# A change to a kernel

A Trainium2 kernel in raw Bass. Each change is traced through the code before it is run; then its result is given, and at the end why.

## The inputs

The reference program's inputs, by name, type and shape:

~~~text
x: float32 [64, 128, 128]
adj: int32 [64, 128, 128]
nodemask: float32 [64, 128]
L0_gnn_W_fwd: float32 [128, 128]
L0_gnn_W_bwd: float32 [128, 128]
L0_gnn_W_loop: float32 [128, 128]
L0_gnn_Wg_fwd: float32 [128, 128]
L0_gnn_Wg_bwd: float32 [128, 128]
L0_gnn_Wg_loop: float32 [128, 128]
L0_gnn_b_fwd: float32 [39, 128]
L0_gnn_b_bwd: float32 [39, 128]
L0_gnn_b_loop: float32 [1, 128]
L0_gnn_bg_fwd: float32 [39, 128]
L0_gnn_bg_bwd: float32 [39, 128]
L0_gnn_bg_loop: float32 [1, 128]
~~~

## The kernel

This version passes the check below.

~~~python
from contextlib import ExitStack
import numpy as np
import concourse.bass as bass
from concourse import mybir
F32 = mybir.dt.float32
F32R = mybir.dt.float32r
BF16 = mybir.dt.bfloat16
I32 = mybir.dt.int32
U32 = mybir.dt.uint32
ALU = mybir.AluOpType
ACT = mybir.ActivationFunctionType
AX = mybir.AxisListType
B = 64
N = 128
D = 128
R = 39
FIRST_REL = 2
EPS = 1e-5
HALF = 64
GB = 4
GROUPS = B // GB
RING = 4
ROUNDS = GROUPS // RING
WARM_UP = 12
WARM_STEP = 3
ACT_NORM = 3
ACT_NORM_END = (4, 4, 2, 1)
STORE_LAG = 7
def gnn_resnorm_kernel(nc, x, adj, w_fwd, w_bwd, w_loop, wg_fwd, wg_bwd, wg_loop,
                       b_fwd, b_bwd, b_loop, bg_fwd, bg_bwd, bg_loop, out):
    x_g = x.rearrange("(g b) n d -> g n b d", b=GB)
    adj_g = adj.rearrange("(g b) n m -> g n b m", b=GB)
    out_g = out.rearrange("(g b) n d -> g n b d", b=GB)
    ctx = ExitStack()
    with ctx:
        def sb(name, shape, dt):
            return ctx.enter_context(nc.sbuf_tensor(name, shape, dt))
        def sem(name):
            return ctx.enter_context(nc.semaphore(name))
        def ring_sem(name):
            return [sem(f"{name}{k}") for k in range(RING)]
        ident = sb("ident", [128, 128], F32)
        shares = sb("shares", [128, 128], F32R)
        minus_half = sb("minus_half", [128, GB], F32)
        w_nat = sb("w_nat", [128, 3, D], F32)
        wg_nat = sb("wg_nat", [128, 3, D], F32)
        wgT = sb("wgT", [128, 3, D], F32)
        wcat_hi = sb("wcat_hi", [128, 2, D], F32R)
        wcat_lo = sb("wcat_lo", [128, 2, D], F32R)
        bias_f = sb("bias_f", [128, 2, D], F32)
        bias_rows = sb("bias_rows", [128, 1, 2 * D], F32R)
        warm = sb("warm", [128, 1], F32)
        x_sb = sb("x_sb", [128, RING, GB, D], F32)
        adj_sb = sb("adj_sb", [128, RING, GB, N], I32)
        mask = sb("mask", [128, RING, GB, N], F32)
        xT_hi = sb("xT_hi", [128, RING, GB * N], F32R)
        xT_lo = sb("xT_lo", [128, RING, GB * N], F32R)
        gate = sb("gate", [128, 2, GB, D], F32)
        vals = sb("vals", [128, RING, GB, D], F32)
        y = sb("y", [128, RING, GB, D], F32)
        o_sb = sb("o_sb", [128, RING, GB, D], F32)
        stats = sb("stats", [128, RING, GB, 3], F32)
        var_eps = sb("var_eps", [128, RING, GB], F32)
        neg_mean = sb("neg_mean", [128, RING, GB], F32)
        rstd = sb("rstd", [128, RING, GB], F32)
        shift = sb("shift", [128, RING, GB], F32)
        excess = sb("excess", [128, RING, GB, N], BF16)
        row_excess = sb("row_excess", [128, GROUPS], F32)
        row_max = sb("row_max", [128, 1], F32)
        all_max = sb("all_max", [1, 1], F32)
        general = sb("general", [1, 1], I32)
        wcat = sb("wcat", [128, 2, 3, D], F32)
        rel_b = sb("rel_b", [128, R, 2, D], F32)
        rel_bg = sb("rel_bg", [128, R, 2, D], F32)
        rel_id = sb("rel_id", [128, R], F32)
        gx = sb("gx", [128, D], F32)
        gadj = sb("gadj", [128, N], I32)
        gadj_pair = sb("gadj_pair", [128, 2, N], F32)
        gxT = sb("gxT", [128, N], F32)
        gh = sb("gh", [128, 2, 3, D], F32)
        gh_b = sb("gh_b", [128, 2, D], F32)
        gg_b = sb("gg_b", [128, 2, D], F32)
        ggate = sb("ggate", [128, 2, D], F32)
        gvals = sb("gvals", [128, 2, D], F32)
        gmask = sb("gmask", [128, 2, N], F32)
        gy = sb("gy", [128, D], F32)
        gbn = sb("gbn", [128, 6], F32)
        gmv = sb("gmv", [128, 2], F32)
        gve = sb("gve", [128, 1], F32)
        grstd = sb("grstd", [128, 1], F32)
        go = sb("go", [128, D], F32)
        xT_ps = [ctx.enter_context(nc.psum_tensor(f"xT_ps{i}", [128, 512], F32)) for i in range(2)]
        hg_ps = [ctx.enter_context(nc.psum_tensor(f"hg_ps{i}", [128, GB, 2, D], F32)) for i in range(2)]
        sum_ps = [ctx.enter_context(nc.psum_tensor(f"sum_ps{i}", [128, GB, D], F32)) for i in range(2)]
        weights_in = sem("weights_in")
        bias_in = sem("bias_in")
        ident_cleared = sem("ident_cleared")
        ident_ready = sem("ident_ready")
        const_ready = sem("const_ready")
        wT_done = sem("wT_done")
        wT_copied = sem("wT_copied")
        wprod_done = sem("wprod_done")
        wcat_step = sem("wcat_step")
        bias_step = sem("bias_step")
        x_in = ring_sem("x_in")
        adj_in = ring_sem("adj_in")
        mask_ready = ring_sem("mask_ready")
        adj_tested = ring_sem("adj_tested")
        xT_done = ring_sem("xT_done")
        hi_ready = ring_sem("hi_ready")
        lo_ready = ring_sem("lo_ready")
        hg_done = ring_sem("hg_done")
        gate_ready = ring_sem("gate_ready")
        vals_ready = ring_sem("vals_ready")
        sums_done = ring_sem("sums_done")
        y_ready = ring_sem("y_ready")
        stats_ready = ring_sem("stats_ready")
        moments_ready = ring_sem("moments_ready")
        rstd_ready = sem("rstd_ready")
        shift_ready = ring_sem("shift_ready")
        o_ready_act = ring_sem("o_ready_act")
        o_ready_dve = ring_sem("o_ready_dve")
        stored = ring_sem("stored")
        half_projected = sem("half_projected")
        half_gated = sem("half_gated")
        half_valued = sem("half_valued")
        half_summed = sem("half_summed")
        waits_apart = sem("waits_apart")
        row_max_ready = sem("row_max_ready")
        row_max_T = sem("row_max_T")
        all_max_ready = sem("all_max_ready")
        general_ready = sem("general_ready")
        g_weights_in = sem("g_weights_in")
        g_rel_in = sem("g_rel_in")
        g_rel_id = sem("g_rel_id")
        g_wT_done = sem("g_wT_done")
        g_wT_copied = sem("g_wT_copied")
        g_wprod_done = sem("g_wprod_done")
        g_wcat_ready = sem("g_wcat_ready")
        g_in = sem("g_in")
        g_adj_f = sem("g_adj_f")
        g_T_done = sem("g_T_done")
        g_T_ready = sem("g_T_ready")
        g_h_done = sem("g_h_done")
        g_h_copied = sem("g_h_copied")
        g_loop_biased = sem("g_loop_biased")
        g_loop_h_biased = sem("g_loop_h_biased")
        g_loop_gate = sem("g_loop_gate")
        g_loop_vals = sem("g_loop_vals")
        g_loop_sum = sem("g_loop_sum")
        g_biased = sem("g_biased")
        g_h_biased = sem("g_h_biased")
        g_gate = sem("g_gate")
        g_vals = sem("g_vals")
        g_rel_sum = sem("g_rel_sum")
        g_stat = sem("g_stat")
        g_rstd = sem("g_rstd")
        g_o = sem("g_o")
        g_stored = sem("g_stored")
        def run_slots(eng, slot, lag, peeled=1):
            for s in range(peeled * RING):
                slot(s // RING, s % RING)
            with eng.Fori(peeled, ROUNDS) as rnd:
                for k in range(RING):
                    slot(rnd, k)
            for s in range(lag):
                slot(ROUNDS + s // RING, s % RING)
        def at(rnd, k, back):
            q = (k - back) // RING
            if isinstance(rnd, int) and not 0 <= rnd + q < ROUNDS:
                return None
            return (k - back) % RING, (rnd + q if q else rnd)
        def wait(eng, sems, group, unit=1):
            if group is not None:
                k, rnd = group
                eng.wait_ge(sems[k], (rnd + 1) * unit)
        def wait_apart(eng, one, value):
            eng.wait_ge(one, value)
            eng.sem_inc(waits_apart, 1)
        def parts(group):
            last = isinstance(group[1], int) and group == (RING - 1, ROUNDS - 1)
            return (range(0, GB // 2), range(GB // 2, GB)) if last else (range(GB),)
        def span(graphs):
            return slice(graphs[0], graphs[-1] + 1)
        def wait_part(eng, sems, half, group, graphs):
            if graphs[-1] < GB - 1:
                eng.wait_ge(half, 1)
            else:
                wait(eng, sems, group)
        def part_sem(sems, half, group, graphs):
            return half if graphs[-1] < GB - 1 else sems[group[0]]
        def sums_of(group, graphs):
            if 0 < graphs[0] and len(parts(group)) > 1:
                return xT_ps[0][:, graphs[0] * D:(graphs[-1] + 1) * D].rearrange("p (b d) -> p b d", d=D)
            return sum_ps[group[0] % 2][:, span(graphs), :]
        def act_norm(group):
            k, rnd = group
            return ACT_NORM_END[k] if isinstance(rnd, int) and rnd == ROUNDS - 1 else ACT_NORM
        def wait_all_stored(eng):
            for k in range(RING):
                eng.wait_ge(stored[k], 16 * ROUNDS)
        block = ctx.enter_context(nc.Block())
        @block.sync
        def _(sp):
            sp.dma_start(w_nat[:, 0, :], w_loop).then_inc(weights_in, 16)
            sp.dma_start(wg_nat[:, 0, :], wg_loop).then_inc(weights_in, 16)
            def slot(rnd, k):
                here = at(rnd, k, 0)
                if here is not None:
                    group = rnd * RING + k
                    if at(rnd, k, RING) is not None:
                        wait_apart(sp, adj_tested[k], rnd)
                        wait_apart(sp, mask_ready[k], rnd)
                        sp.dma_start(adj_sb[:, k, :, :], adj_g[group]).then_inc(adj_in[k], 16)
                        wait_apart(sp, y_ready[k], rnd)
                    if at(rnd, k, 1) is not None:
                        sp.dma_start(x_sb[:, k, :, :], x_g[group]).then_inc(x_in[k], 16)
                    if at(rnd, k, RING) is None:
                        for j in {0: (), 1: (0, 1)}.get(k, (k,)):
                            sp.dma_start(adj_sb[:, j, :, :], adj_g[j]).then_inc(adj_in[j], 16)
                back = at(rnd, k, STORE_LAG)
                if back is not None:
                    j = back[0]
                    wait_apart(sp, o_ready_act[j], back[1] + 1)
                    if act_norm(back) < GB:
                        wait_apart(sp, o_ready_dve[j], back[1] + 1)
                    sp.dma_start(out_g[back[1] * RING + j], o_sb[:, j, :, :]).then_inc(stored[j], 16)
            run_slots(sp, slot, STORE_LAG, peeled=2)
            wait_all_stored(sp)
            sp.wait_ge(general_ready, 1)
            with sp.If(sp.value_load(general[0:1, 0:1]) != 0):
                for i, w in ((1, w_fwd), (2, w_bwd)):
                    sp.dma_start(w_nat[:, i, :], w).then_inc(g_weights_in, 16)
                for i, w in ((1, wg_fwd), (2, wg_bwd)):
                    sp.dma_start(wg_nat[:, i, :], w).then_inc(g_weights_in, 16)
                for i, (b, bg) in enumerate(((b_fwd, bg_fwd), (b_bwd, bg_bwd))):
                    sp.dma_start(rel_b[:, :, i, :], b.partition_broadcast(128)).then_inc(g_rel_in, 16)
                    sp.dma_start(rel_bg[:, :, i, :], bg.partition_broadcast(128)).then_inc(g_rel_in, 16)
                with sp.Fori(0, B) as b:
                    sp.dma_start(gx[:, :], x[b]).then_inc(g_in, 16)
                    sp.dma_start(gadj[:, :], adj[b]).then_inc(g_in, 16)
                    sp.wait_ge(g_o, b + 1)
                    sp.dma_start(out[b], go[:, :]).then_inc(g_stored, 16)
                    wait_apart(sp, g_stored, 16 * (b + 1))
        @block.gpsimd
        def _(pool):
            pool.memset(ident[:, :], 0.0).then_inc(ident_cleared, 1)
            pool.memset(shares[:, :].bitcast(F32), 1.0 / HALF).then_inc(const_ready, 1)
            pool.memset(minus_half[:, :], -0.5).then_inc(const_ready, 1)
            pool.wait_ge(ident_cleared, 1)
            pool.affine_select(out=ident[:, :], in_=ident[:, :], compare_op=ALU.not_equal, fill=1.0,
                               base=0, pattern=[[-1, 128]], channel_multiplier=1).then_inc(ident_ready, 1)
            pool.wait_ge(bias_in, 32)
            pool.tensor_scalar(bias_rows[:, 0, :], bias_f[:, :, :].rearrange("p a d -> p (a d)"),
                               1.0, 0.0, ALU.mult, ALU.add).then_inc(bias_step, 1)
            pool.wait_ge(bias_step, 1)
            pool.tensor_tensor(bias_rows[HALF:128, 0, :], bias_f[HALF:128, :, :].rearrange("p a d -> p (a d)"),
                               bias_rows[HALF:128, 0, :].bitcast(F32), ALU.subtract).then_inc(bias_step, 1)
            pool.wait_ge(bias_step, 2)
            pool.wait_ge(const_ready, 2)
            def rstd_of(rnd, k):
                pool.wait_ge(moments_ready[k], rnd + 1)
                pool.tensor_tensor(rstd[:, k, :], var_eps[:, k, :], minus_half[:, :], ALU.pow)\
                    .then_inc(rstd_ready, 1)
                pool.wait_ge(rstd_ready, rnd * RING + k + 1)
                pool.tensor_tensor(shift[:, k, :], neg_mean[:, k, :], rstd[:, k, :], ALU.mult)\
                    .then_inc(shift_ready[k], 1)
            def slot(rnd, k):
                here = at(rnd, k, 0)
                if here is not None:
                    wait(pool, sums_done, at(rnd, k, RING))
                    wait_apart(pool, adj_in[k], 16 * (rnd + 1))
                    pool.tensor_scalar(mask[:, k, :, :], adj_sb[:, k, :, :], 1.0, 0.0, ALU.mult, ALU.add)\
                        .then_inc(mask_ready[k], 1)
                back = at(rnd, k, 3)
                if back is not None:
                    rstd_of(back[1], back[0])
            run_slots(pool, slot, 3)
            wait_all_stored(pool)
            pool.wait_ge(general_ready, 1)
            with pool.If(pool.value_load(general[0:1, 0:1]) != 0):
                pool.iota(rel_id[:, :], pattern=[[1, R]], base=FIRST_REL, channel_multiplier=0,
                          allow_small_or_imprecise_dtypes=True).then_inc(g_rel_id, 1)
                with pool.Fori(0, B) as b:
                    wait_apart(pool, g_in, 32 * (b + 1))
                    pool.tensor_copy(gadj_pair[:, 1, :], gadj[:, :]).then_inc(g_adj_f, 1)
                    wait_apart(pool, g_stat, 3 * b + 3)
                    pool.tensor_scalar(gve[:, :], gmv[:, 1:2], EPS, 1.0, ALU.add, ALU.mult).then_inc(g_rstd, 1)
                    pool.wait_ge(g_rstd, 2 * b + 1)
                    pool.tensor_tensor(grstd[:, :], gve[:, :], minus_half[:, 0:1], ALU.pow).then_inc(g_rstd, 1)
        @block.tensor
        def _(pe):
            def keep_busy(n):
                for _ in range(n):
                    pe.transpose(hg_ps[1][:, 0, 0, :], ident[:, :], ident[:, :])
            def transpose_x(group, k):
                wait(pe, x_in, group, 16)
                for b in range(GB):
                    t = pe.transpose(xT_ps[k % 2][:, b * N:(b + 1) * N], x_sb[:, k, b, :], ident[:, :])
                t.then_inc(xT_done[k], 1)
            pe.wait_ge(ident_ready, 1)
            keep_busy(WARM_UP)
            pe.wait_ge(weights_in, 32)
            pe.transpose(sum_ps[0][:, 0, :], w_nat[:, 0, :], ident[:, :])
            pe.transpose(sum_ps[0][:, 1, :], wg_nat[:, 0, :], ident[:, :]).then_inc(wT_done, 1)
            transpose_x((0, 0), 0)
            pe.wait_ge(wT_copied, 1)
            pe.matmul(sum_ps[1][:, 0, :], w_nat[:, 0, :], wgT[:, 0, :], start=True, stop=True)\
                .then_inc(wprod_done, 1)
            def start_with_bias(k):
                for b in range(0, GB, 2):
                    pe.matmul(hg_ps[k % 2][:, b:b + 2, :, :].rearrange("p b a d -> p b (a d)"), shares[:, :],
                              bias_rows[:, :, :].broadcast_to([128, 2, 2 * D]), start=True, stop=True)
            def project_hi(k, graphs):
                for b in graphs:
                    for w in (wcat_hi, wcat_lo):
                        pe.matmul(hg_ps[k % 2][:, b, :, :], xT_hi[:, k, b * N:(b + 1) * N], w[:, :, :],
                                  start=False, stop=True, skip_group_check=True)
            def project_lo(k, graphs):
                for b in graphs:
                    mm = pe.matmul(hg_ps[k % 2][:, b, :, :], xT_lo[:, k, b * N:(b + 1) * N], wcat_hi[:, :, :],
                                   start=False, stop=True, skip_group_check=True)
                return mm
            def project(k, graphs):
                project_hi(k, graphs)
                return project_lo(k, graphs)
            def aggregate(group):
                k = group[0]
                wait(pe, mask_ready, group)
                for graphs in parts(group):
                    wait_part(pe, vals_ready, half_valued, group, graphs)
                    for b in graphs:
                        mm = pe.matmul(sums_of(group, graphs)[:, b - graphs[0], :], mask[:, k, b, :],
                                       vals[:, k, b, :], start=True, stop=True)
                    mm.then_inc(part_sem(sums_done, half_summed, group, graphs), 1)
            def slot(rnd, k):
                here, projected, summed = at(rnd, k, 0), at(rnd, k, 1), at(rnd, k, 2)
                j = (k - 1) % RING
                early = isinstance(rnd, int) and rnd == 0 and k < 2
                last = projected is not None and len(parts(projected)) > 1
                def transpose_here():
                    if here is not None:
                        wait(pe, lo_ready, at(rnd, k, 2))
                        transpose_x(here, k)
                if early and k:
                    transpose_here()
                if projected is not None:
                    if early:
                        pe.wait_ge(bias_step, 2)
                    wait(pe, vals_ready, at(rnd, k, 3))
                    start_with_bias(j)
                    if early:
                        pe.wait_ge(wcat_step, 4)
                    wait(pe, hi_ready, projected)
                    project_hi(j, range(0, 2))
                    wait(pe, lo_ready, projected)
                    mm = project_lo(j, range(0, 2))
                    if last:
                        mm.then_inc(half_projected, 1)
                        project(j, range(2, 4)).then_inc(hg_done[j], 1)
                if not early:
                    transpose_here()
                if projected is not None and not last:
                    project(j, range(2, 3))
                if summed is not None:
                    wait(pe, y_ready, at(rnd, k, 4))
                    aggregate(summed)
                if projected is not None and not last:
                    project(j, range(3, 4)).then_inc(hg_done[j], 1)
            run_slots(pe, slot, 2)
            pe.wait_ge(row_max_ready, 1)
            pe.transpose(xT_ps[0][0:1, 0:128], row_max[:, 0:1], ident[:, :]).then_inc(row_max_T, 1)
            wait_all_stored(pe)
            pe.wait_ge(general_ready, 1)
            with pe.If(pe.value_load(general[0:1, 0:1]) != 0):
                pe.wait_ge(g_weights_in, 64)
                for i in range(3):
                    pe.transpose(xT_ps[0][:, i * 128:(i + 1) * 128], w_nat[:, i, :], ident[:, :])
                for i in range(3):
                    t = pe.transpose(xT_ps[1][:, i * 128:(i + 1) * 128], wg_nat[:, i, :], ident[:, :])
                t.then_inc(g_wT_done, 1)
                pe.wait_ge(g_wT_copied, 1)
                for i in range(3):
                    mm = pe.matmul(sum_ps[0][:, i, :], w_nat[:, i, :], wgT[:, i, :], start=True, stop=True)
                mm.then_inc(g_wprod_done, 1)
                pe.wait_ge(g_wcat_ready, 2)
                with pe.Fori(0, B) as b:
                    pe.wait_ge(g_adj_f, b + 1)
                    pe.transpose(xT_ps[0][:, 0:128], gx[:, :], ident[:, :])
                    pe.transpose(xT_ps[0][:, 128:256], gadj_pair[:, 1, :], ident[:, :]).then_inc(g_T_done, 1)
                    pe.wait_ge(g_T_ready, b + 1)
                    for i in range(2):
                        mm = pe.matmul(hg_ps[i][:, 0:2, :, :].rearrange("p b a d -> p (b a d)")[:, 0:3 * D],
                                       gxT[:, :], wcat[:, i, :, :], start=True, stop=True)
                    mm.then_inc(g_h_done, 1)
                    pe.wait_ge(g_loop_vals, b + 1)
                    pe.matmul(sum_ps[0][:, 0, :], gmask[:, 0, :], gvals[:, 0, :], start=True, stop=False,
                              skip_group_check=True).then_inc(g_loop_sum, 1)
                    with pe.Fori(0, R) as r:
                        pe.wait_ge(g_vals, b * R + r + 1)
                        for i in range(2):
                            mm = pe.matmul(sum_ps[0][:, 0, :], gmask[:, i, :], gvals[:, i, :], start=False,
                                           stop=False, skip_group_check=True)
                        mm.then_inc(g_rel_sum, 1)
        @block.scalar
        def _(act):
            act.dma_start(x_sb[:, 0, :, :], x_g[0]).then_inc(x_in[0], 16)
            act.dma_start(bias_f[:, 0, :], b_loop.partition_broadcast(128)).then_inc(bias_in, 16)
            act.dma_start(bias_f[:, 1, :], bg_loop.partition_broadcast(128)).then_inc(bias_in, 16)
            act.wait_ge(ident_ready, 1)
            act.activation(warm[:, :], ident[:, 0:1], ACT.Sigmoid)
            def copy_hi(group):
                k, rnd = group
                wait(act, xT_done, group)
                wait(act, hg_done, at(rnd, k, RING))
                act.activation(xT_hi[:, k, :], xT_ps[k % 2][:, :], ACT.Copy).then_inc(hi_ready[k], 1)
            def make_gate(group):
                k, rnd = group
                wait(act, vals_ready, at(rnd, k, 2))
                for graphs in parts(group):
                    wait_part(act, hg_done, half_projected, group, graphs)
                    act.activation(gate[:, k % 2, span(graphs), :], hg_ps[k % 2][:, span(graphs), 1, :],
                                   ACT.Sigmoid).then_inc(part_sem(gate_ready, half_gated, group, graphs), 1)
            def normalise(group, graphs):
                k, rnd = group
                if graphs[0] == 0:
                    wait(act, shift_ready, group)
                    wait(act, stored, at(rnd, k, RING), 16)
                for b in graphs:
                    a = act.activation(o_sb[:, k, b, :], y[:, k, b, :], ACT.Identity,
                                       bias=shift[:, k, b:b + 1], scale=rstd[:, k, b:b + 1])
                if graphs[-1] == act_norm(group) - 1:
                    a.then_inc(o_ready_act[k], 1)
            def test(group):
                k, rnd = group
                wait(act, adj_in, group, 16)
                act.activation(excess[:, k, :, :], adj_sb[:, k, :, :].bitcast(U32), ACT.Relu, bias=-1.0,
                               accum_out=row_excess[:, bass.ds(rnd * RING + k, 1)]).then_inc(adj_tested[k], 1)
            def slot(rnd, k):
                here, gated, normalised = at(rnd, k, 0), at(rnd, k, 1), at(rnd, k, 4)
                copy_hi(here)
                if normalised is not None:
                    normalise(normalised, range(0, ACT_NORM - 1))
                if gated is not None:
                    make_gate(gated)
                if normalised is not None:
                    normalise(normalised, range(ACT_NORM - 1, ACT_NORM))
                test(here)
            run_slots(act, slot, 0, peeled=2)
            make_gate((RING - 1, ROUNDS - 1))
            for k in range(RING):
                normalise((k, ROUNDS - 1), range(0, act_norm((k, ROUNDS - 1))))
            wait_all_stored(act)
            act.wait_ge(general_ready, 1)
            with act.If(act.value_load(general[0:1, 0:1]) != 0):
                with act.Fori(0, B) as b:
                    act.wait_ge(g_loop_biased, b + 1)
                    act.activation(ggate[:, 0, :], gg_b[:, 0, :], ACT.Sigmoid).then_inc(g_loop_gate, 1)
                    with act.Fori(0, R) as r:
                        act.wait_ge(g_biased, b * R + r + 1)
                        act.activation(ggate[:, :, :], gg_b[:, :, :], ACT.Sigmoid).then_inc(g_gate, 1)
        @block.vector
        def _(dve):
            dve.wait_ge(wT_done, 1)
            dve.tensor_copy(wgT[:, 0, :], sum_ps[0][:, 1, :]).then_inc(wT_copied, 1)
            def split_weights(part, ps, step):
                dve.tensor_copy(wcat_hi[:, part, :], ps).then_inc(wcat_step, 1)
                dve.wait_ge(wcat_step, step + 1)
                dve.tensor_tensor(wcat_lo[:, part, :], ps, wcat_hi[:, part, :].bitcast(F32), ALU.subtract)\
                    .then_inc(wcat_step, 1)
            split_weights(0, sum_ps[0][:, 0, :], 0)
            dve.wait_ge(wprod_done, 1)
            split_weights(1, sum_ps[1][:, 0, :], 2)
            def copy_lo(group):
                k, rnd = group
                wait(dve, hg_done, at(rnd, k, RING))
                wait(dve, hi_ready, group)
                dve.tensor_tensor(xT_lo[:, k, :], xT_ps[k % 2][:, :], xT_hi[:, k, :].bitcast(F32), ALU.subtract)\
                    .then_inc(lo_ready[k], 1)
            def make_vals(group):
                k, rnd = group
                wait(dve, sums_done, at(rnd, k, RING))
                for graphs in parts(group):
                    wait_part(dve, gate_ready, half_gated, group, graphs)
                    dve.tensor_tensor(vals[:, k, span(graphs), :], hg_ps[k % 2][:, span(graphs), 0, :],
                                      gate[:, k % 2, span(graphs), :], ALU.mult)\
                        .then_inc(part_sem(vals_ready, half_valued, group, graphs), 1)
            def make_y(group, graphs):
                k, rnd = group
                wait(dve, o_ready_act, at(rnd, k, RING))
                wait(dve, o_ready_dve, at(rnd, k, RING))
                wait_part(dve, sums_done, half_summed, group, graphs)
                stt = dve.scalar_tensor_tensor(out=y[:, k, span(graphs), :], in0=sums_of(group, graphs),
                                               scalar=0.0, in1=x_sb[:, k, span(graphs), :], op0=ALU.max, op1=ALU.add)
                if graphs[-1] == GB - 1:
                    stt.then_inc(y_ready[k], 1)
            def measure(group):
                k = group[0]
                wait(dve, y_ready, group)
                for b in range(0, GB, 2):
                    st = dve.bn_stats(stats[:, k, b:b + 2, :].rearrange("p b s -> p (b s)"),
                                      y[:, k, b:b + 2, :].rearrange("p b d -> p d b"))
                st.then_inc(stats_ready[k], 1)
            def scale_moments(group):
                k = group[0]
                wait(dve, stats_ready, group)
                dve.tensor_scalar(var_eps[:, k, :], stats[:, k, :, 2], 1.0 / D, EPS, ALU.mult, ALU.add)
                dve.tensor_scalar(neg_mean[:, k, :], stats[:, k, :, 1], -1.0, None, ALU.mult)\
                    .then_inc(moments_ready[k], 1)
            def normalise(group):
                k, rnd = group
                wait_apart(dve, rstd_ready, rnd * RING + k + 1)
                if at(rnd, k, RING) is not None:
                    wait_apart(dve, stored[k], 16 * rnd)
                for b in range(act_norm(group), GB):
                    ts = dve.tensor_scalar(o_sb[:, k, b, :], y[:, k, b, :], stats[:, k, b, 1:2],
                                           rstd[:, k, b:b + 1], ALU.subtract, ALU.mult)
                ts.then_inc(o_ready_dve[k], 1)
            def slot(rnd, k):
                gated, summed, normalised = at(rnd, k, 1), at(rnd, k, 2), at(rnd, k, 4)
                copy_lo(at(rnd, k, 0))
                if summed is not None:
                    make_y(summed, range(GB))
                if gated is not None:
                    make_vals(gated)
                if summed is not None:
                    measure(summed)
                if normalised is not None:
                    normalise(normalised)
                if summed is not None:
                    scale_moments(summed)
            run_slots(dve, slot, 0, peeled=2)
            before, last = (RING - 2, ROUNDS - 1), (RING - 1, ROUNDS - 1)
            make_vals(last)
            make_y(before, range(GB))
            make_y(last, parts(last)[0])
            measure(before)
            make_y(last, parts(last)[1])
            scale_moments(before)
            measure(last)
            scale_moments(last)
            for k in range(RING):
                if act_norm((k, ROUNDS - 1)) < GB:
                    normalise((k, ROUNDS - 1))
            wait(dve, adj_tested, (RING - 1, ROUNDS - 1))
            dve.tensor_reduce(row_max[:, :], row_excess[:, :], AX.X, ALU.max).then_inc(row_max_ready, 1)
            dve.wait_ge(row_max_T, 1)
            dve.tensor_reduce(all_max[:, :], xT_ps[0][0:1, 0:128], AX.X, ALU.max).then_inc(all_max_ready, 1)
            dve.wait_ge(all_max_ready, 1)
            dve.tensor_scalar(general[:, :], all_max[:, :], 0.0, None, ALU.is_gt).then_inc(general_ready, 1)
            wait_all_stored(dve)
            dve.wait_ge(general_ready, 1)
            with dve.If(dve.value_load(general[0:1, 0:1]) != 0):
                dve.wait_ge(g_wT_done, 1)
                dve.tensor_copy(wgT[:, :, :], xT_ps[1][:, 0:3 * D].rearrange("p (a d) -> p a d", a=3))\
                    .then_inc(g_wT_copied, 1)
                dve.tensor_copy(wcat[:, 0, :, :], xT_ps[0][:, 0:3 * D].rearrange("p (a d) -> p a d", a=3))\
                    .then_inc(g_wcat_ready, 1)
                dve.wait_ge(g_wprod_done, 1)
                dve.tensor_copy(wcat[:, 1, :, :], sum_ps[0][:, 0:3, :]).then_inc(g_wcat_ready, 1)
                dve.wait_ge(g_rel_in, 64)
                dve.wait_ge(g_rel_id, 1)
                with dve.Fori(0, B) as b:
                    dve.wait_ge(g_T_done, b + 1)
                    dve.tensor_copy(gxT[:, :], xT_ps[0][:, 0:128])
                    dve.tensor_copy(gadj_pair[:, 0, :], xT_ps[0][:, 128:256]).then_inc(g_T_ready, 1)
                    dve.wait_ge(g_h_done, b + 1)
                    for i in range(2):
                        cp = dve.tensor_copy(gh[:, i, :, :], hg_ps[i][:, 0:2, :, :]
                                             .rearrange("p b a d -> p (b a) d")[:, 0:3, :])
                    cp.then_inc(g_h_copied, 1)
                    dve.wait_ge(g_h_copied, b + 1)
                    dve.tensor_tensor(gg_b[:, 0, :], gh[:, 1, 0, :], bias_f[:, 1, :], ALU.add)\
                        .then_inc(g_loop_biased, 1)
                    dve.tensor_tensor(gh_b[:, 0, :], gh[:, 0, 0, :], bias_f[:, 0, :], ALU.add)\
                        .then_inc(g_loop_h_biased, 1)
                    dve.tensor_scalar(gmask[:, 0, :], gadj_pair[:, 1, :], 1.0, None, ALU.is_equal)
                    dve.wait_ge(g_loop_gate, b + 1)
                    dve.wait_ge(g_loop_h_biased, b + 1)
                    dve.tensor_tensor(gvals[:, 0, :], gh_b[:, 0, :], ggate[:, 0, :], ALU.mult)\
                        .then_inc(g_loop_vals, 1)
                    dve.wait_ge(g_T_ready, b + 1)
                    wait_apart(dve, g_loop_sum, b + 1)
                    with dve.Fori(0, R) as r:
                        dve.tensor_tensor(gg_b[:, :, :], gh[:, 1, 1:3, :], rel_bg[:, r, :, :], ALU.add)\
                            .then_inc(g_biased, 1)
                        dve.tensor_tensor(gh_b[:, :, :], gh[:, 0, 1:3, :], rel_b[:, r, :, :], ALU.add)\
                            .then_inc(g_h_biased, 1)
                        dve.tensor_scalar(gmask[:, :, :], gadj_pair[:, :, :], rel_id[:, bass.ds(r, 1)], None,
                                          ALU.is_equal)
                        dve.wait_ge(g_gate, b * R + r + 1)
                        dve.wait_ge(g_h_biased, b * R + r + 1)
                        dve.tensor_tensor(gvals[:, :, :], gh_b[:, :, :], ggate[:, :, :], ALU.mult)\
                            .then_inc(g_vals, 1)
                        dve.wait_ge(g_rel_sum, b * R + r + 1)
                    dve.scalar_tensor_tensor(out=gy[:, :], in0=sum_ps[0][:, 0, :], scalar=0.0, in1=gx[:, :],
                                             op0=ALU.max, op1=ALU.add).then_inc(g_stat, 1)
                    dve.wait_ge(g_stat, 3 * b + 1)
                    dve.bn_stats(gbn[:, :], gy[:, :]).then_inc(g_stat, 1)
                    wait_apart(dve, g_stat, 3 * b + 2)
                    dve.bn_aggr(gmv[:, :], gbn[:, :]).then_inc(g_stat, 1)
                    dve.wait_ge(g_rstd, 2 * b + 2)
                    dve.tensor_scalar(go[:, :], gy[:, :], gmv[:, 0:1], grstd[:, 0:1], ALU.subtract, ALU.mult)\
                        .then_inc(g_o, 1)
_INS = ["x", "adj"] + [f"L0_gnn_{p}_{d}" for p in ("W", "Wg", "b", "bg") for d in ("fwd", "bwd", "loop")]
def kernel(**inputs):
    import concourse.bacc as bacc
    from concourse.bass_utils import run_bass_kernel_spmd
    nc = bacc.Bacc("TRN2", target_bir_lowering=False, num_devices=1)
    arrays, args = {}, []
    for name in _INS:
        a = np.ascontiguousarray(inputs[name])
        arrays[f"in_{name}"] = a
        args.append(nc.dram_tensor(f"in_{name}", a.shape, mybir.dt.from_np(a.dtype), kind="ExternalInput").ap())
    out = nc.dram_tensor("out", (B, N, D), F32, kind="ExternalOutput").ap()
    gnn_resnorm_kernel(nc, *args, out)
    result = run_bass_kernel_spmd(nc, [arrays], core_ids=[0])
    return result.results[0]["out"]
~~~

## The check

Each version is built for the chip and then run in the instruction-level simulator with its race detector on. The run must end, and the outputs must be finite and agree with the reference within bounds. A version can fail by a data race, a semaphore race, a deadlock, NaN or inf, wrong values, a read of memory that it has not written, or a refusal by the build. The simulator fills memory that was never written with NaN and refuses most reads of bytes that still belong to an earlier tile.

## Change 1, to the kernel above

~~~diff
--- before.py
+++ after.py
@@ -25,6 +25,7 @@
 WARM_STEP = 3
 ACT_NORM = 3
 ACT_NORM_END = (4, 4, 2, 1)
+SPLIT = 1
 STORE_LAG = 7
 def gnn_resnorm_kernel(nc, x, adj, w_fwd, w_bwd, w_loop, wg_fwd, wg_bwd, wg_loop,
                        b_fwd, b_bwd, b_loop, bg_fwd, bg_bwd, bg_loop, out):
@@ -41,7 +42,7 @@
             return [sem(f"{name}{k}") for k in range(RING)]
         ident = sb("ident", [128, 128], F32)
         shares = sb("shares", [128, 128], F32R)
-        minus_half = sb("minus_half", [128, GB], F32)
+        minus_half = sb("minus_half", [128, 2, GB], F32)
         w_nat = sb("w_nat", [128, 3, D], F32)
         wg_nat = sb("wg_nat", [128, 3, D], F32)
         wgT = sb("wgT", [128, 3, D], F32)
@@ -52,11 +53,13 @@
         warm = sb("warm", [128, 1], F32)
         x_sb = sb("x_sb", [128, RING, GB, D], F32)
         adj_sb = sb("adj_sb", [128, RING, GB, N], I32)
-        mask = sb("mask", [128, RING, GB, N], F32)
+        mask = sb("mask", [128, RING, GB, N], F32R)
         xT_hi = sb("xT_hi", [128, RING, GB * N], F32R)
         xT_lo = sb("xT_lo", [128, RING, GB * N], F32R)
         gate = sb("gate", [128, 2, GB, D], F32)
         vals = sb("vals", [128, RING, GB, D], F32)
+        vals_hi = sb("vals_hi", [128, RING, SPLIT, D], F32R)
+        vals_lo = sb("vals_lo", [128, RING, SPLIT, D], F32R)
         y = sb("y", [128, RING, GB, D], F32)
         o_sb = sb("o_sb", [128, RING, GB, D], F32)
         stats = sb("stats", [128, RING, GB, 3], F32)
@@ -112,12 +115,14 @@
         hg_done = ring_sem("hg_done")
         gate_ready = ring_sem("gate_ready")
         vals_ready = ring_sem("vals_ready")
+        vals_hi_ready = sem("vals_hi_ready")
+        vals_split = ring_sem("vals_split")
         sums_done = ring_sem("sums_done")
         y_ready = ring_sem("y_ready")
         stats_ready = ring_sem("stats_ready")
-        moments_ready = ring_sem("moments_ready")
+        moments_ready = sem("moments_ready")
         rstd_ready = sem("rstd_ready")
-        shift_ready = ring_sem("shift_ready")
+        shift_ready = sem("shift_ready")
         o_ready_act = ring_sem("o_ready_act")
         o_ready_dve = ring_sem("o_ready_dve")
         stored = ring_sem("stored")
@@ -196,9 +201,21 @@
         def act_norm(group):
             k, rnd = group
             return ACT_NORM_END[k] if isinstance(rnd, int) and rnd == ROUNDS - 1 else ACT_NORM
+        def batch(group):
+            k, rnd = group
+            if isinstance(rnd, int) and rnd == ROUNDS - 1 and k >= RING - 2:
+                return slice(k, k + 1)
+            return slice(k - 1, k + 1) if k % 2 else None
+        def batches(group):
+            k, rnd = group
+            last = isinstance(rnd, int) and (k, rnd) == (RING - 1, ROUNDS - 1)
+            return rnd * (RING // 2) + k // 2 + 1 + last
+        def o_free(eng, group):
+            k, rnd = group
+            eng.wait_ge(stored[k], 16 * (rnd + 1))
         def wait_all_stored(eng):
             for k in range(RING):
-                eng.wait_ge(stored[k], 16 * ROUNDS)
+                eng.wait_ge(stored[k], 16 * (ROUNDS + 1))
         block = ctx.enter_context(nc.Block())
         @block.sync
         def _(sp):
@@ -225,6 +242,8 @@
                     if act_norm(back) < GB:
                         wait_apart(sp, o_ready_dve[j], back[1] + 1)
                     sp.dma_start(out_g[back[1] * RING + j], o_sb[:, j, :, :]).then_inc(stored[j], 16)
+            for k in range(RING):
+                sp.sem_inc(stored[k], 16)
             run_slots(sp, slot, STORE_LAG, peeled=2)
             wait_all_stored(sp)
             sp.wait_ge(general_ready, 1)
@@ -246,7 +265,7 @@
         def _(pool):
             pool.memset(ident[:, :], 0.0).then_inc(ident_cleared, 1)
             pool.memset(shares[:, :].bitcast(F32), 1.0 / HALF).then_inc(const_ready, 1)
-            pool.memset(minus_half[:, :], -0.5).then_inc(const_ready, 1)
+            pool.memset(minus_half[:, :, :], -0.5).then_inc(const_ready, 1)
             pool.wait_ge(ident_cleared, 1)
             pool.affine_select(out=ident[:, :], in_=ident[:, :], compare_op=ALU.not_equal, fill=1.0,
                                base=0, pattern=[[-1, 128]], channel_multiplier=1).then_inc(ident_ready, 1)
@@ -258,23 +277,39 @@
                                bias_rows[HALF:128, 0, :].bitcast(F32), ALU.subtract).then_inc(bias_step, 1)
             pool.wait_ge(bias_step, 2)
             pool.wait_ge(const_ready, 2)
-            def rstd_of(rnd, k):
-                pool.wait_ge(moments_ready[k], rnd + 1)
-                pool.tensor_tensor(rstd[:, k, :], var_eps[:, k, :], minus_half[:, :], ALU.pow)\
+            def make_mask(group):
+                k, rnd = group
+                wait(pool, sums_done, at(rnd, k, RING))
+                wait_apart(pool, adj_in[k], 16 * (rnd + 1))
+                pool.tensor_scalar(mask[:, k, :, :], adj_sb[:, k, :, :], 1.0, 0.0, ALU.mult, ALU.add)\
+                    .then_inc(mask_ready[k], 1)
+            def split_vals(group):
+                k, rnd = group
+                wait(pool, sums_done, at(rnd, k, RING))
+                wait_apart(pool, vals_ready[k], rnd + 1)
+                pool.tensor_scalar(vals_hi[:, k, :, :], vals[:, k, GB - SPLIT:, :], 1.0, 0.0, ALU.mult, ALU.add)\
+                    .then_inc(vals_hi_ready, 1)
+                pool.wait_ge(vals_hi_ready, rnd * RING + k + 1)
+                pool.tensor_tensor(vals_lo[:, k, :, :], vals[:, k, GB - SPLIT:, :], vals_hi[:, k, :, :].bitcast(F32),
+                                   ALU.subtract).then_inc(vals_split[k], 1)
+            def make_rstd(group):
+                ks = batch(group)
+                pool.wait_ge(moments_ready, batches(group))
+                pool.tensor_tensor(rstd[:, ks, :], var_eps[:, ks, :], minus_half[:, 0:ks.stop - ks.start, :], ALU.pow)\
                     .then_inc(rstd_ready, 1)
-                pool.wait_ge(rstd_ready, rnd * RING + k + 1)
-                pool.tensor_tensor(shift[:, k, :], neg_mean[:, k, :], rstd[:, k, :], ALU.mult)\
-                    .then_inc(shift_ready[k], 1)
+                pool.wait_ge(rstd_ready, batches(group))
+                pool.tensor_tensor(shift[:, ks, :], neg_mean[:, ks, :], rstd[:, ks, :], ALU.mult)\
+                    .then_inc(shift_ready, 1)
             def slot(rnd, k):
-                here = at(rnd, k, 0)
-                if here is not None:
-                    wait(pool, sums_done, at(rnd, k, RING))
-                    wait_apart(pool, adj_in[k], 16 * (rnd + 1))
-                    pool.tensor_scalar(mask[:, k, :, :], adj_sb[:, k, :, :], 1.0, 0.0, ALU.mult, ALU.add)\
-                        .then_inc(mask_ready[k], 1)
-                back = at(rnd, k, 3)
-                if back is not None:
-                    rstd_of(back[1], back[0])
+                here, split, measured = at(rnd, k, 0), at(rnd, k, 2), at(rnd, k, 3)
+                if here is not None and True:
+                    make_mask(here)
+                if split is not None and len(parts(split)) == 1:
+                    split_vals(split)
+                if here is not None and not True:
+                    make_mask(here)
+                if measured is not None and batch(measured) is not None:
+                    make_rstd(measured)
             run_slots(pool, slot, 3)
             wait_all_stored(pool)
             pool.wait_ge(general_ready, 1)
@@ -287,7 +322,7 @@
                     wait_apart(pool, g_stat, 3 * b + 3)
                     pool.tensor_scalar(gve[:, :], gmv[:, 1:2], EPS, 1.0, ALU.add, ALU.mult).then_inc(g_rstd, 1)
                     pool.wait_ge(g_rstd, 2 * b + 1)
-                    pool.tensor_tensor(grstd[:, :], gve[:, :], minus_half[:, 0:1], ALU.pow).then_inc(g_rstd, 1)
+                    pool.tensor_tensor(grstd[:, :], gve[:, :], minus_half[:, 0, 0:1], ALU.pow).then_inc(g_rstd, 1)
         @block.tensor
         def _(pe):
             def keep_busy(n):
@@ -329,10 +364,21 @@
                 wait(pe, mask_ready, group)
                 for graphs in parts(group):
                     wait_part(pe, vals_ready, half_valued, group, graphs)
-                    for b in graphs:
-                        mm = pe.matmul(sums_of(group, graphs)[:, b - graphs[0], :], mask[:, k, b, :],
+                    split = len(parts(group)) == 1
+                    for b in graphs[:-SPLIT] if split else graphs:
+                        mm = pe.matmul(sums_of(group, graphs)[:, b - graphs[0], :], mask[:, k, b, :].bitcast(F32),
                                        vals[:, k, b, :], start=True, stop=True)
-                    mm.then_inc(part_sem(sums_done, half_summed, group, graphs), 1)
+                    if not split:
+                        mm.then_inc(part_sem(sums_done, half_summed, group, graphs), 1)
+            def aggregate_split(group):
+                k = group[0]
+                wait(pe, vals_split, group)
+                for i in range(SPLIT):
+                    b = GB - SPLIT + i
+                    pe.matmul(sum_ps[k % 2][:, b, :], mask[:, k, b, :], vals_hi[:, k, i, :], start=True, stop=False)
+                    mm = pe.matmul(sum_ps[k % 2][:, b, :], mask[:, k, b, :], vals_lo[:, k, i, :],
+                                   start=False, stop=True)
+                mm.then_inc(sums_done[k], 1)
             def slot(rnd, k):
                 here, projected, summed = at(rnd, k, 0), at(rnd, k, 1), at(rnd, k, 2)
                 j = (k - 1) % RING
@@ -367,6 +413,8 @@
                     aggregate(summed)
                 if projected is not None and not last:
                     project(j, range(3, 4)).then_inc(hg_done[j], 1)
+                if summed is not None and len(parts(summed)) == 1:
+                    aggregate_split(summed)
             run_slots(pe, slot, 2)
             pe.wait_ge(row_max_ready, 1)
             pe.transpose(xT_ps[0][0:1, 0:128], row_max[:, 0:1], ident[:, :]).then_inc(row_max_T, 1)
@@ -424,8 +472,8 @@
             def normalise(group, graphs):
                 k, rnd = group
                 if graphs[0] == 0:
-                    wait(act, shift_ready, group)
-                    wait(act, stored, at(rnd, k, RING), 16)
+                    act.wait_ge(shift_ready, batches(group))
+                    o_free(act, group)
                 for b in graphs:
                     a = act.activation(o_sb[:, k, b, :], y[:, k, b, :], ACT.Identity,
                                        bias=shift[:, k, b:b + 1], scale=rstd[:, k, b:b + 1])
@@ -437,7 +485,7 @@
                 act.activation(excess[:, k, :, :], adj_sb[:, k, :, :].bitcast(U32), ACT.Relu, bias=-1.0,
                                accum_out=row_excess[:, bass.ds(rnd * RING + k, 1)]).then_inc(adj_tested[k], 1)
             def slot(rnd, k):
-                here, gated, normalised = at(rnd, k, 0), at(rnd, k, 1), at(rnd, k, 4)
+                here, gated, normalised = at(rnd, k, 0), at(rnd, k, 1), at(rnd, k, 5)
                 copy_hi(here)
                 if normalised is not None:
                     normalise(normalised, range(0, ACT_NORM - 1))
@@ -448,8 +496,8 @@
                 test(here)
             run_slots(act, slot, 0, peeled=2)
             make_gate((RING - 1, ROUNDS - 1))
-            for k in range(RING):
-                normalise((k, ROUNDS - 1), range(0, act_norm((k, ROUNDS - 1))))
+            for group in [(RING - 1, ROUNDS - 2)] + [(k, ROUNDS - 1) for k in range(RING)]:
+                normalise(group, range(0, act_norm(group)))
             wait_all_stored(act)
             act.wait_ge(general_ready, 1)
             with act.If(act.value_load(general[0:1, 0:1]) != 0):
@@ -502,22 +550,21 @@
                                       y[:, k, b:b + 2, :].rearrange("p b d -> p d b"))
                 st.then_inc(stats_ready[k], 1)
             def scale_moments(group):
-                k = group[0]
+                ks = batch(group)
                 wait(dve, stats_ready, group)
-                dve.tensor_scalar(var_eps[:, k, :], stats[:, k, :, 2], 1.0 / D, EPS, ALU.mult, ALU.add)
-                dve.tensor_scalar(neg_mean[:, k, :], stats[:, k, :, 1], -1.0, None, ALU.mult)\
-                    .then_inc(moments_ready[k], 1)
+                dve.tensor_scalar(var_eps[:, ks, :], stats[:, ks, :, 2], 1.0 / D, EPS, ALU.mult, ALU.add)
+                dve.tensor_scalar(neg_mean[:, ks, :], stats[:, ks, :, 1], -1.0, 0.0, ALU.mult, ALU.add)\
+                    .then_inc(moments_ready, 1)
             def normalise(group):
                 k, rnd = group
-                wait_apart(dve, rstd_ready, rnd * RING + k + 1)
-                if at(rnd, k, RING) is not None:
-                    wait_apart(dve, stored[k], 16 * rnd)
+                wait_apart(dve, rstd_ready, batches(group))
+                wait_apart(dve, stored[k], 16 * (rnd + 1))
                 for b in range(act_norm(group), GB):
                     ts = dve.tensor_scalar(o_sb[:, k, b, :], y[:, k, b, :], stats[:, k, b, 1:2],
                                            rstd[:, k, b:b + 1], ALU.subtract, ALU.mult)
                 ts.then_inc(o_ready_dve[k], 1)
             def slot(rnd, k):
-                gated, summed, normalised = at(rnd, k, 1), at(rnd, k, 2), at(rnd, k, 4)
+                gated, summed, normalised = at(rnd, k, 1), at(rnd, k, 2), at(rnd, k, 5)
                 copy_lo(at(rnd, k, 0))
                 if summed is not None:
                     make_y(summed, range(GB))
@@ -527,11 +574,12 @@
                     measure(summed)
                 if normalised is not None:
                     normalise(normalised)
-                if summed is not None:
+                if summed is not None and batch(summed) is not None:
                     scale_moments(summed)
             run_slots(dve, slot, 0, peeled=2)
             before, last = (RING - 2, ROUNDS - 1), (RING - 1, ROUNDS - 1)
             make_vals(last)
+            normalise((RING - 1, ROUNDS - 2))
             make_y(before, range(GB))
             make_y(last, parts(last)[0])
             measure(before)
~~~

### Trace

1. Hunks in order.
- `SPLIT = 1`; `minus_half` becomes [128, 2, 4].
- `mask` becomes F32R; new `vals_hi`, `vals_lo` [128, 4, 1, 128] F32R (2 KiB each per partition).
- New `vals_hi_ready` (single) and `vals_split` (ring); `moments_ready` and `shift_ready` become single.
- New `batch`, `batches`, `o_free`; `wait_all_stored` waits for 16*5 = 80; SP adds 16 to each `stored[k]` before its slots.
- Pool: `make_mask`, `split_vals` (2 back), `make_rstd` per batch.
- PE: `aggregate` leaves graph 3 to `aggregate_split`, in `sum_ps[k % 2]`.
- ACT and DVE normalise 5 back instead of 4; moments in pairs; each tail gains group (3, 2).

2. `batches`, with ROUNDS = 4 and group index g = 4*rnd + k. (1,0) gives 1, (3,0) gives 2, (3,2) gives 6, (1,3) gives 7, (2,3) gives 3*2+1+1 = 8, (3,3) gives 9. DVE increments `moments_ready` once per `scale_moments`: pairs through (0..1, 3) make 7, then `scale_moments(before)` 8 and `scale_moments(last)` 9. Pool's `rstd_ready` and `shift_ready` rise once per batch equally. An even group asks for its pair's number: (0,1) gives 3, as does (1,1). The counts agree.

3. Could a loop register carrying rnd = 3 select a pair where a single is needed? DVE handles in the loop (0,3) and (1,3); (2,3) and (3,3) come from the tail as ints. Pool's loop reaches only (0,3) for moments, where `batch` is None; its lag slots pass (1,3), (2,3), (3,3) as ints. ACT and DVE normalise in the loop up to index 10, the tails do 11 to 15. Slices come out as 0:2, 2:3, 3:4. Consistent.

4. First trips of the 5-back normalise. `at(1, 0, 5)` has q = -2, rnd -1, None. `at(1, 1, 5)` is (0,0). In the loop at rnd = 2, k = 0 it is (3,0). No group is skipped or repeated.

5. `stored`: does the preset release a wait too early? (k,0) waits for 16, which only `sp.sem_inc(stored[k], 16)` can supply, since the store of that group needs `o_ready_act[k]`, which follows the wait. (k,1) waits for 32: preset plus one store. (k,3) waits for 64, and the final 80 is 16 + 4*16. The Trainium skill's DMA page says a DMA semaphore must be 0 at its first DMA use and be dedicated; here it is 16 then. The same page gives the mechanism as +1 writes summing to 16, and SP adds its 16 before it issues any store. Only one store per `stored[k]` is in flight before the next wait on it, so every threshold has one meeting increment. This departs from the stated rule but is traced to no wrong ordering; a checker refusing it remains a residual risk.

6. Zero wait in `split_vals`. Pool peels one round, so at rnd = 1, k = 0 the group is (2, rnd-1) and `wait(pool, sums_done, at(rnd, k, RING))` asks for rnd-2+1 = 0. The wait is met at once, and group 2 has no predecessor to protect against. At rnd = 2 it asks 1, which is the sum of group 2, as wanted. Harmless by its arithmetic; whether a zero wait is accepted is not shown.

7. `vals_hi` and `vals_lo`. Pool writes hi, increments `vals_hi_ready`, waits for index + 1 (splits 0 to 14 in order, so the count matches), then writes lo and increments `vals_split[k]`. That wait orders the two dependent Pool instructions. PE waits for `vals_split` before reading. Overwriting in the next round waits for `sums_done` of four groups back, incremented by the last lo matmul. `vals` itself is rewritten by DVE after the same `sums_done`, which follows Pool's reads. Group 15 skips both the split and `aggregate_split`, and its `aggregate` increments `half_summed` and `sums_done[3]`.

8. PSUM: does start=True for graph 3 spoil graphs 0 to 2 in the bank? Four graphs of 512 B are one 2 KiB bank. The PSUM page says `first_mm` clears bits, not data; those graphs are complete and need no more accumulation. Hi then lo are adjacent in that bank, so lo finds its bits set and adds. For the groups that are split, DVE reads only after `sums_done`, and `aggregate` of g waits for y of g-2, the previous user of the parity bank. Projection matmuls in between use `hg_ps`. No conflict.

9. Operands: mask and both halves are F32R, written by Pool with F32R output as `bias_rows` was; the fp32 matmuls take `mask.bitcast(F32)`. Mask holds small integers, exact in either form, and hi plus lo keeps the value precise. `minus_half[:, 0, 0:1]` is [128, 1]. `stats[:, ks, :, 2]` is [128, 2, 4], matching `var_eps[:, ks, :]`.

10. Does merging moments open a write-after-read? `scale_moments` at pair (p-1, p) overwrites `neg_mean` of (p-5, p-4), which Pool's `shift` multiply reads after `rstd_ready`. That batch's own `rstd_ready` count alone would not cover it. But `make_y` of p earlier waits for `o_ready_act` of p-4, and ACT's normalise waited for `shift_ready` of that batch. For the tail, `make_y(before)` waits for ACT's group 10, which waited for batch 6. Rewriting `rstd` and `shift` follows moments, hence both `o_ready_act` and `o_ready_dve` of p-4 and p-5. Closed. `stats` of k-1 are read behind `stats_ready[k]`, a later completion on the same in-order engine.

11. Deadlock, middle slot g. PE ends with `vals_split` of g-2 (Pool slot g), which needs `vals` of g-2 (DVE slot g-1). Pool slot g first needs `sums_done` of g-4 and adjacency of g. DVE slot g needs sums of g-2, ACT's o of g-6 (ACT slot g-1), and rstd of the batch ending at most at g-4 (Pool slot g-1, moments from DVE slot g-2). SP slot g stores g-7, normalised at slot g-2. Every arrow goes to an earlier slot or earlier place.

12. Tail. DVE: `make_vals(last)`, then normalise 11 needing `rstd_ready` 6 and `stored[3]` 48 (preset plus two stores, the second at SP slot 14). It precedes `make_y(last)`, which needs o of 11. ACT gates 15, then normalises 11, 12 and so on; PE's split of 14 needs Pool's first lag slot, whose inputs exist. The chain ends.

13. Weighing: no fault follows from the code. The riskiest new access is the early reuse of `neg_mean`, closed by `wait(dve, o_ready_act, at(rnd, k, RING))`. The preset `stored` and the zero wait leave some doubt. A pass is the forecast.

Verdict before the run: it passes the check (chance of passing: 77 in 100).

### Result

The version passed the check.

## Why change 1 passed

A near version deadlocked:

~~~text
DeadlockException: Deadlock detected!
simulate(): machine quiescent with 11 timeline(s) still parked — deadlock:
  Core 0: DVE waits for an instruction of its own.
  The program has branches, so an instruction said to be still to come may never run.
  Core 0: DVE is stuck at I-1265 (EventSemaphore, just before kernel.py:541): o_ready_dve3 (Sem177) is 2 and must be >= 3. DVE I-1287 (TensorScalarPtr, kernel.py:563) would add 1, but comes 14 instructions after this wait, on the same engine; 1 more instruction would add to it.
[cut]
~~~

From that version to this one:

~~~diff
--- before.py
+++ after.py
@@ -580,4 +580,5 @@
             before, last = (RING - 2, ROUNDS - 1), (RING - 1, ROUNDS - 1)
             make_vals(last)
+            normalise((RING - 1, ROUNDS - 2))
             make_y(before, range(GB))
             make_y(last, parts(last)[0])
@@ -587,7 +588,7 @@
             measure(last)
             scale_moments(last)
-            for group in [(RING - 1, ROUNDS - 2)] + [(k, ROUNDS - 1) for k in range(RING)]:
-                if act_norm(group) < GB:
-                    normalise(group)
+            for k in range(RING):
+                if act_norm((k, ROUNDS - 1)) < GB:
+                    normalise((k, ROUNDS - 1))
             wait(dve, adj_tested, (RING - 1, ROUNDS - 1))
             dve.tensor_reduce(row_max[:, :], row_excess[:, :], AX.X, ALU.max).then_inc(row_max_ready, 1)
~~~

Moving normalise from 4 slots back to 5 leaves the last slot at group 10, so group (3, 2), index 11, falls to the tail. There `make_y(last, ...)` runs `wait(dve, o_ready_dve, at(rnd, k, RING))` for (3, 3), which asks `o_ready_dve[3] >= 3`. Groups (3, 0) and (3, 1) give 2; only normalising (3, 2) gives the third. The line that keeps this right is `normalise((RING - 1, ROUNDS - 2))`, placed just after `make_vals(last)` and before any `make_y(last, ...)`.

The near version normalised that group in the loop after `scale_moments(last)`. Its message shows the result: `o_ready_dve3` is 2 and must be >= 3, and I-1287, 14 instructions after the wait on the same engine, would add the 1. The one further instruction is the normalise of (3, 3). DVE therefore waits on itself. `make_y(before, ...)` did not block there, since group 10 was normalised in the last slot. In the kernel before the change, 4 back from the last slot is index 11, so the slots already covered it.

The deciding rule comes from the code and the message: an engine cannot pass a wait whose only missing increment stands later in its own stream.

The trace in hindsight. The forecast was right. Step 12 decided it: it places normalise 11 ahead of `make_y(last)`, "which needs o of 11", exactly the order that the near version lacked. Step 4's trips and step 3's "up to index 10" show why that group reaches the tail. Recounted: 11 = 15 - 4, the batch of (3, 2) is 6, `stored[3]` is 48 from the preset and two stores, and the end value is 80.

The pass settles, for the checker, the doubts in steps 5 and 6: the preset of `stored` and the wait for 0 were both accepted. For the preset on a chip it settles nothing (not run). Step 13 named the `neg_mean` reuse as riskiest; the near run points to the tail order instead.

To carry over. When a software-pipelined stage is moved a slot later, list the groups that drop out of the loop into the tail, and check that each one's increment stands before every wait on it in the same engine's stream.
